# A change to a kernel

A Trainium2 kernel in raw Bass. Each change is traced through the code before it is run; then its result is given, and at the end why.

## The inputs

From the reference program:

~~~python
kernel_name = 'mk_seq_postln_d2_jaxref_r4_7ae0bc'
~~~

The reference program's inputs, by name, type and shape:

~~~text
L0_attn_x: float32 [2, 1024, 512]
L0_attn_cos: float32 [1024, 32]
L0_attn_sin: float32 [1024, 32]
L0_attn_Wq: float32 [512, 512]
L0_attn_Wk: float32 [512, 512]
L0_attn_Wv: float32 [512, 512]
L0_attn_Wo: float32 [512, 512]
L0_ffn_gate_up_packed: int32 [2816, 64]
L0_ffn_gate_up_scales: float16 [4, 2816]
L0_ffn_down_packed: int32 [512, 176]
L0_ffn_down_scales: float16 [11, 512]
L1_attn_Wq: float32 [32, 512]
L1_attn_Wk: float32 [32, 512]
L1_attn_Wog: float32 [512, 512]
L1_attn_Wig: float32 [512, 512]
L1_attn_Wo: float32 [512, 512]
L1_attn_g_norm_w: float32 [512]
L1_ffn_router_weight: float32 [512]
L1_ffn_router_bias: float32 [1]
L1_ffn_w1: float32 [512, 2048]
L1_ffn_b1: float32 [2048]
L1_ffn_w2: float32 [2048, 512]
L1_ffn_b2: float32 [512]
~~~

## The kernel

This version passes the check below. Parts that the changes do not touch are left out, as marked.

~~~python
from contextlib import ExitStack
import concourse.bass as bass
from concourse import mybir
F32 = mybir.dt.float32
F32R = mybir.dt.float32r
F16 = mybir.dt.float16
I32 = mybir.dt.int32
U16 = mybir.dt.uint16
ALU = mybir.AluOpType
ACT = mybir.ActivationFunctionType
AX = mybir.AxisListType
ds = bass.ds
P = 128
NB = 2
T = 1024
C = 512
KC = C // P
BLK = 512
TB = BLK // P
NBLK = NB * T // BLK
# ... lines 21 to 53 left out
class Constants:
    def __init__(self, nc, ctx):
        def sb(name, shape, dt=F32):
            return ctx.enter_context(nc.sbuf_tensor(name, shape, dt))
        self.ident = sb("ident", [P, P])
        self.ones = sb("ones", [P, P])
        self.before = sb("before", [P, P])
# ... lines 61 to 95 left out
class Carried:
    def __init__(self, nc, ctx):
# ... lines 98 to 100 left out
        ctx.enter_context(nc.sbuf_tensor("arena", [P, size // 4], F32))
        self.ps = ctx.enter_context(nc.psum_tensor("ps", [P, 8, 512], F32))
        put = self.put
# ... lines 104 to 117 left out
    def put(self, name, shape, at, dt=F32):
        return self.nc.alloc_sbuf_tensor_at(name, shape, dt, offset=self.at + int(at * 1024))
def linear_attention(nc, x_in, xT, wT, gu_packed, gu_scales, dn_packed, dn_scales, dn_parts, carried, const):
    ctx, sems = ExitStack(), []
    ctx.callback(clear_semaphores, nc, sems)
    with ctx:
        def sb(name, shape, dt=F32):
            return ctx.enter_context(nc.sbuf_tensor(name, shape, dt))
# ... lines 126 to 128 left out
        put = carried.put
# ... lines 130 to 170 left out
        ps = carried.ps
        KV, SMALL, PROJ, GROUP, ROWS_T = 0, 1, 4, 4, 0
# ... lines 173 to 433 left out
        def _(dve):
# ... lines 435 to 469 left out
            def kv_blocks(b):
# ... lines 471 to 475 left out
                dve.tensor_tensor(kv[b][:, :, :].rearrange("p g (h e) -> p g h e", e=DH),
                                  sums[:, :, 0:DH].unsqueeze(2).to_broadcast([P, KC, HG, DH]),
                                  mask.unsqueeze(1).to_broadcast([P, KC, HG, DH]), ALU.mult).then_inc(s_kvb, 1)
                dve.tensor_tensor(k_sum[b][:, :, PAD:PAD + SEL], sums[:, :, DH:DH + 1].to_broadcast([P, KC, HG]),
                                  mask[:, :, 0].unsqueeze(1).to_broadcast([P, KC, HG]), ALU.mult).then_inc(s_ks, 1)
# ... lines 481 to 492 left out
            def normalised(b, h, g):
                dve.wait_ge(s_bc, 2 * b + h + 1)
                dve.tensor_tensor(q[b][h][:, g, :], ps[:, GROUP + g, :], q[b][h][:, g, :], ALU.mult).then_inc(s_qs, 1)
# ... lines 496 to 501 left out
            def residual(b, t):
# ... lines 503 to 507 left out
                dve.tensor_tensor(r, ps[:, Y_BANK[b][t], :], r, ALU.add).then_inc(s_r, 1)
            def statistics(b, t):
# ... lines 510 to 517 left out
                dve.tensor_scalar(var[t % 2][:, :], mv[mv_of(b, t)][:, 1:2], LN_EPS, None, ALU.add).then_inc(s_var, 1)
# ... lines 519 to 526 left out
            dve.tensor_scalar(shift[:, :], lane[:, :], -1.0, 28.0, ALU.mult, ALU.add).then_inc(s_shift, 1)
# ... lines 528 to 611 left out
        def _(pool):
# ... lines 613 to 623 left out
            for i in range(NB * NT - 1):
# ... lines 625 to 631 left out
                pool.tensor_tensor(scale[:, :], var[i % 2][:, :], const.minus_half[:, 0:1], ALU.pow).then_inc(s_rstd, 1)
                if i < NB * NT - 2:
                    pool.wait_ge(s_rstd, i + 1)
                    pool.tensor_scalar(off[i % 2][:, :], mv[t % 3][:, 0:1], scale[:, :], -1.0, ALU.mult, ALU.mult).then_inc(s_shf, 1)
        @block.tensor
        def _(pe):
            def warm_up(count):
                pe.wait_ge(const.steps, 1)
                for _ in range(count):
                    pe.matmul(ps[:, 3, 0:P], const.ones[:, :], const.ones[:, :], start=True, stop=True)
            def tile_kv(b, n, weights=(WK, WV)):
                i = NT * b + n
                h, t = n // TB, n % TB
                bank = PROJ + 2 * (n % 2)
# ... lines 646 to 706 left out
            def normalisers(b, h):
# ... lines 708 to 713 left out
                for t in range(TB):
                    for g in range(KC):
                        ins = pe.matmul(ps[g * DH:(g + 1) * DH, SMALL, 0:P], k_sum[b][:, g, PAD - SEL * t:PAD - SEL * t + DH],
                                        q[b][h][:, g, t * P:(t + 1) * P], start=(t == 0), stop=(t == TB - 1), skip_group_check=True)
# ... lines 718 to 753 left out
            def transpose_rows(c):
# ... lines 755 to 757 left out
                for t in range(TB):
                    ins = pe.transpose(ps[:, ROWS_T, t * P:(t + 1) * P], x[0][:, t, c * P:(c + 1) * P], const.ident[:, :])
# ... lines 760 to 799 left out
class FinishRows:
    def __init__(self, nc, x, y, junk, const, sb, sem):
        self.x, self.y, self.junk, self.const = x, y, junk, const
        self.ss = sb("ss", [P, TB])
        self.ms = sb("fms", [P, TB])
# ... lines 805 to 811 left out
        self.s_ss = sem("squares_summed")
        self.s_ms = sem("mean_square_ready")
# ... lines 814 to 820 left out
    def take(self, act, b, t, y, s_dn):
        act.wait_ge(s_dn, IT * (b + 1))
        act.wait_ge(self.s_r, TB * b)
        act.activation(self.y[:, t, :], y, ACT.Copy).then_inc(self.s_ye, 1)
    def squares(self, act, b, tiles):
        act.wait_ge(self.s_ye, TB * (b + 1))
        act.wait_ge(self.s_ms, b)
        for t in tiles:
            act.wait_ge(self.s_ss, TB * b + t)
            act.activation(self.junk[:, :], self.y[:, t, :], ACT.Square, accum_out=self.ss[:, t:t + 1]).then_inc(self.s_ss, 1)
    def mean_square(self, dve, b):
        dve.wait_ge(self.s_ss, TB * b + TB)
        dve.tensor_scalar(self.ms[:, :], self.ss[:, :], 1.0 / C, RMS_EPS, ALU.mult, ALU.add).then_inc(self.s_ms, 1)
    def inverse_rms(self, pool, b):
        pool.wait_ge(self.s_ms, b + 1)
        pool.tensor_tensor(self.rms[:, :], self.ms[:, :], self.const.minus_half[:, :], ALU.pow).then_inc(self.s_rms, 1)
    def residual(self, dve, b, t):
# ... lines 838 to 840 left out
        dve.scalar_tensor_tensor(out=x[:, t, :], in0=self.y[:, t, :], scalar=self.rms[:, t:t + 1], in1=x[:, t, :],
                                 op0=ALU.mult, op1=ALU.add).then_inc(self.s_r, 1)
# ... lines 843 to 848 left out
    def variance(self, dve, b):
# ... lines 850 to 854 left out
        dve.tensor_scalar(self.var[:, :], self.mv[:, :, 1], LN_EPS, None, ALU.add).then_inc(self.s_var, 1)
    def inverse_std(self, pool, b):
        pool.wait_ge(self.s_var, b + 1)
        pool.tensor_tensor(self.rstd[:, :], self.var[:, :], self.const.minus_half[:, :], ALU.pow).then_inc(self.s_rstd, 1)
# ... lines 859 to 865 left out
    def normalise(self, dve, b, t):
# ... lines 867 to 869 left out
        dve.tensor_scalar(x[:, t, :], x[:, t, :], self.mv[:, t, 0:1], self.rstd[:, t:t + 1], ALU.subtract,
                          ALU.mult).then_inc(self.s_out, 1)
HALF = 64
DK = 32
DOWN = 2
GLA_EPS = 1e-5
# ... lines 876 to 879 left out
def feed_forward_to_end(nc, carried, dn_packed, dn_parts, wqkT, wogT, wigT, woT, norm_w, router_w, router_b, x3, score,
                        w1, b1, w2, b2, pairs, out, const):
    ctx, sems = ExitStack(), []
    ctx.callback(nc.clear_and_free_semaphores, sems)
    with ctx:
        def sb(name, shape, dt=F32):
            return ctx.enter_context(nc.sbuf_tensor(name, shape, dt))
# ... lines 887 to 891 left out
        REP = P // DK
        w_cols = [P, C, C, C]
        put = carried.put
# ... lines 895 to 918 left out
        p_lo = put("p_lo", [P, KC, BLK], 176, F32R)
        q_state = put("q_state", [P, TB, REP, DK], 72)
        k_end = put("k_end", [P, TB, DK], 74)
# ... lines 922 to 928 stand in the diff
        soft = put("soft", [P, TB, REP, DK], 194)
        decay = put("decay", [P, 4, TB, DK], 196)
        qx, qs, kx, ks = (put(name, [P, TB, DK], 198 + i / 2) for i, name in enumerate(("qx", "qs", "kx", "ks")))
        k_pair = put("k_pair", [P, TB, 2, DK], 200)
        q_pair = put("q_pair", [P, TB, 2, DK], 201)
# ... lines 934 to 942 left out
        dec = sb("dec", [P, TB])
        ms = sb("ms", [P, TB])
# ... lines 945 to 985 left out
        p_st = put("p_st", [P, 2, 6], 150 + 4 / 8)
        p_mv = [put(f"p_mv{i}", [P, 2, 2], 150 + (5 + i) / 8) for i in range(2)]
        p_var = [put(f"p_var{i}", [P, 2], 150 + (7 + i) / 8) for i in range(2)]
# ... lines 989 to 995 stand in the diff
        LATE_Y = 1
        s_nw = sem("norm_w_loaded")
        s_w = [sem(f"gw_loaded{i}") for i in range(NW)]
# ... lines 999 to 1021 left out
        s_ftt = sem("features_transposed")
        s_pt = sem("pairs_taken")
        s_qt = sem("queries_taken")
        s_a = sem("scores_done")
        s_at = sem("scores_masked")
        s_su = sem("state_update_done")
        s_s = sem("state_ready")
        s_two = sem("two_chunks_done")
        s_pz = sem("pair_rows_zeroed")
        s_o = sem("o_done")
# ... lines 1032 to 1034 left out
        s_ss = sem("o_squares_summed")
# ... lines 1036 to 1039 left out
        s_sg = sem("gsilu_done")
# ... lines 1041 to 1045 left out
        s_ms = sem("gmean_square_ready")
# ... lines 1047 to 1084 left out
        s_sb = sem("scores_taken")
        s_cnt = sem("counted")
# ... lines 1087 to 1120 left out
        rows = FinishRows(nc, x, y_sb, f_junk, const, sb, sem)
        block = ctx.enter_context(nc.Block())
        LAST = NBLK - 1
# ... lines 1124 to 1132 left out
        def qk_bank(n):
            return F if n else FG
        def token_bank(n):
            return TOK if n else FG + 1
        def tokens(n):
            if n == 0:
                return first_tokens[:, :, :]
            return ps[:, token_bank(n), :].rearrange("p (t f) -> p t f", t=TB)[:, :, 0:2 * DK]
        def gate_bank(n, m):
            return (0, 1, 2, AS)[m] if n == 0 else (Y, 0, Y, 1)[m]
        def out_at(n, j):
            return (3 + j % 2, slice((j // 2) * P, (j // 2 + 1) * P)) if n == 0 else (j, slice(0, P))
        def out_chunks(n):
            if n == 0:
                return ps[:, 3:5, 0:2 * P].rearrange("p a (h c) -> p h a c", c=P)
# ... lines 1148 to 1155 stand in the diff
            return FG + c if k <= NBLK + 1 else F
        NPL = NB * NT8 // 2
        NPB = NPL // NB
        PLAIN_0 = 2
# ... lines 1160 to 1171 left out
        def _(sp):
# ... lines 1173 to 1186 left out
            sp.dma_start(w_raw[WQK][:, :, 0:2 * DK], wqkT).then_inc(s_w[WQK], 16)
            sp.dma_start(w_raw[WQK][:, :, 2 * DK:P], wqkT).then_inc(s_w[WQK], 16)
# ... lines 1189 to 1199 left out
            sp.dma_start(rw_sb[:, :], router_w.to_broadcast([P, C])).then_inc(s_rw, 16)
            def chunk(n):
                kind, i = chunks[n]
                if n == 0:
# ... lines 1204 to 1210 stand in the diff
            def store(n):
                for t in range(TB):
                    sp.wait_ge(s_out, TB * n + t + 1)
                    sp.dma_start(x3[TB * n + t, :, :], x[n][:, t, :]).then_inc(s_sto[n], 16)
# ... lines 1215 to 1246 left out
        def _(act):
            def weight_high(i):
                act.wait_ge(s_w[i], 32 if i == WQK else 16)
                act.activation(w_hi[i][:, :, :], w_raw[i][:, :, :], ACT.Copy).then_inc(s_wh, 1)
            def x_high(k, c):
                act.wait_ge(s_tp, KC * (k - 1) + c + 1)
                act.activation(xt_hi[k % 2][:, c, :], ps[:, x_bank(k, c), :], ACT.Copy).then_inc(s_xth, 1)
            def down_values(j):
# ... lines 1255 to 1257 left out
                act.activation(dn_val[:, j - DN_SLOTS, :], nib[j - DN_SLOTS][:, :].bitcast(F16)[:, 1:2 * C:2], ACT.Copy,
                               scale=FP16_UNBIAS).then_inc(s_dv, 1)
            def first_group(b, j, part):
# ... lines 1261 to 1266 left out
                act.activation(acc[part][u // 2 % 2][:, :], ps[:, FG, :], ACT.Copy, scale=gu_scale[:, part * IT + j, 0:1]).then_inc(s_g0, 1)
# ... lines 1268 to 1273 left out
            def f_high(k):
                act.wait_ge(s_h, k + 1)
                act.wait_ge(s_dn, max(0, k - HS + 1))
                act.activation(f_hi[k % HS][:, :], f_sg[k % 2][:, :], ACT.Copy).then_inc(s_hh, 1)
            def take_qk(n):
                act.wait_ge(s_qk, n + 1)
                act.wait_ge(s_sum, n)
                act.activation(qk_f[:, :], ps[:, qk_bank(n), :], ACT.Copy).then_inc(s_qkf, 1)
            def take_first_tokens():
                act.wait_ge(s_tok, 1)
                act.activation(first_tokens[:, :, :], ps[:, token_bank(0), :].rearrange("p (t f) -> p t f", t=TB)[:, :, 0:2 * DK],
                               ACT.Copy).then_inc(s_tkc, 1)
            def exponentials(n):
                act.wait_ge(s_qx, n + 1)
                act.activation(kx[:, :, :], tokens(n)[:, :, DK:2 * DK], ACT.Exp, scale=-1.0).then_inc(s_ke, 1)
                act.activation(qx[:, :, :], qx[:, :, :], ACT.Exp).then_inc(s_qe, 1)
            def softplus(n):
# ... lines 1291 to 1294 left out
                act.activation(soft[:, :, :, :], kx[:, :, :].unsqueeze(2).to_broadcast([P, TB, REP, DK]), ACT.Ln, bias=1.0).then_inc(s_sp, 1)
            def decays(n):
                act.wait_ge(s_sum, n + 1)
                act.wait_ge(s_s, TB * n)
                act.activation(decay[:, :, :, :].rearrange("p a t d -> p (a t d)"), ps[:, qk_bank(n), :], ACT.Exp, scale=-1.0)
                act.activation(grow[:, :, :].rearrange("p t d -> p (t d)"), ps[:, qk_bank(n), 0:P], ACT.Exp)
                act.activation(dec[:, :], ps[:, token_bank(n), D_COL:D_COL + TB], ACT.Exp, scale=-1.0).then_inc(s_dec, 1)
            def take_pairs(n, t):
                i = TB * n + t
                act.wait_ge(s_ftt, i + 1)
                if n:
# ... lines 1306 to 1318 stand in the diff
                act.wait_ge(s_go, KC * n)
                act.wait_ge(s_of, TB * n)
                act.activation(chunks_of_tile(n, o_hi[:, :, t * P:(t + 1) * P]), out_chunks(n), ACT.Copy).then_inc(s_oh, 1)
            def silu(n, m):
# ... lines 1323 to 1326 left out
                elif m >= 2:
                    act.wait_ge(s_ss, TB * n + TB)
                act.activation(sg[m][:, :], ps[:, gate_bank(n, m), :], ACT.Silu).then_inc(s_sg, 1)
            def fold_norm_w(chunks_of_c):
                act.wait_ge(s_nw, 16)
                act.wait_ge(s_w[WO], 16)
                for c in chunks_of_c:
                    act.activation(w_hi[WO][:, c, :], w_raw[WO][:, c, :], ACT.Copy, scale=nw[:, c:c + 1]).then_inc(s_fold, 1)
            def p_high(n, m):
                act.wait_ge(s_p, KC * n + m + 1)
                act.wait_ge(s_y, TB * n)
                act.activation(p_hi[:, m, :], sg[m][:, :], ACT.Copy).then_inc(s_ph, 1)
            def upper_half(n):
# ... lines 1340 to 1353 left out
                act.activation(m_hi[n][:, :, :], raw(n), ACT.Copy).then_inc(m_wh, 1)
# ... lines 1355 to 1358 left out
            def take_scores(b, bank):
                act.wait_ge(s_bc, b + 1)
                act.activation(scores[b][:, :].rearrange("p (a n) -> p a n", a=2), ps[:, bank:bank + 2, :], ACT.Copy).then_inc(s_sb, 1)
            def selected_high(b):
                for c in range(KC):
                    act.wait_ge(m_tp, KC * b + c + 1)
                    act.activation(mxt_hi[:, c, :], ps[:, H + c, :], ACT.Copy).then_inc(m_xth, 1)
            for b in range(NBLK):
                for j in range(IT):
# ... lines 1368 to 1389 left out
                    else:
                        act.activation(late_y[:, :], ps[:, LATE_Y, :], ACT.Copy).then_inc(s_ly, 1)
# ... lines 1392 to 1409 left out
            for n in range(NBLK):
# ... lines 1411 to 1454 left out
                if n == 2:
                    take_scores(0, BC)
# ... lines 1457 to 1467 left out
            for b in range(NB):
                if b:
                    selected_high(b)
                for j in range(FT + 1):
                    if j < FT:
# ... lines 1473 to 1479 left out
                        act.activation(h_hi[j % HS][:, :], h[j % 2][:, :], ACT.Copy).then_inc(m_hh, 1)
# ... lines 1481 to 1489 left out
            for t in range(TB - 1):
# ... lines 1491 to 1493 left out
                act.activation(m_shift[:, t:t + 1], m_neg[:, t:t + 1], ACT.Copy, scale=m_rstd[:, t:t + 1]).then_inc(m_sf, 1)
# ... lines 1495 to 1498 left out
        def _(dve):
# ... lines 1500 to 1508 left out
            def late_rows(u):
                r = x[LAST][:, TB - 1, :]
                if u == 12:
                    r = x[LAST][:, TB - 2, :]
                    dve.tensor_scalar(r, r, carried.last_mv[:, 0:1], carried.last_rstd[:, :], ALU.subtract, ALU.mult).then_inc(s_late, 1)
                elif u == 9:
                    dve.wait_ge(s_ly, 1)
                    dve.tensor_tensor(r, late_y[:, :], r, ALU.add).then_inc(s_late, 1)
# ... lines 1517 to 1519 left out
                elif u == 11:
# ... lines 1521 to 1524 left out
                    dve.tensor_scalar(carried.late_var[:, :], carried.late_mv[:, 1:2], LN_EPS, None, ALU.add).then_inc(s_late, 1)
                elif u == 15:
                    dve.wait_ge(s_lrstd, 1)
                    dve.tensor_scalar(r, r, carried.late_mv[:, 0:1], carried.late_rstd[:, :], ALU.subtract, ALU.mult).then_inc(s_late, 1)
# ... lines 1529 to 1533 left out
            def groups(b, j, part):
                u = unit(b, j, part)
                a = acc[part][u // 2 % 2]
                for c in range(1, KC):
# ... lines 1538 to 1542 left out
                    dve.scalar_tensor_tensor(out=a[:, :], in0=ps[:, FG + c, :], scalar=gu_scale[:, part * IT + j, c:c + 1],
                                             in1=a[:, :], op0=ALU.mult, op1=ALU.add).then_inc(s_acc, 1)
# ... lines 1545 to 1547 left out
            def folded_low(chunks_of_c):
                for c in chunks_of_c:
                    dve.wait_ge(s_fold, c + 1)
                    ins = dve.scalar_tensor_tensor(out=w_lo[WO][:, c, :], in0=w_raw[WO][:, c, :], scalar=nw[:, c:c + 1],
                                                   in1=w_hi[WO][:, c, :].bitcast(F32), op0=ALU.mult, op1=ALU.subtract)
                if c == KC - 1:
                    ins.then_inc(s_wl, 1)
            def q_shift(n):
# ... lines 1556 to 1559 left out
                dve.tensor_reduce(q_max[:, :], tokens(n)[:, :, 0:DK], AX.X, ALU.max).then_inc(s_qm, 1)
                dve.wait_ge(s_qm, n + 1)
                dve.tensor_tensor(qx[:, :, :], tokens(n)[:, :, 0:DK], q_max[:, :].unsqueeze(2).to_broadcast([P, TB, DK]),
                                  ALU.subtract).then_inc(s_qx, 1)
            def k_plus_one(n):
                dve.wait_ge(s_ke, n + 1)
                dve.tensor_scalar(kx[:, :, :], kx[:, :, :], 1.0, None, ALU.add).then_inc(s_k1, 1)
# ... lines 1567 to 1572 left out
            def q_normalise(n):
                dve.wait_ge(s_qe, n + 1)
                dve.tensor_reduce(q_sum[:, :], qx[:, :, :], AX.X, ALU.add).then_inc(s_qn, 1)
# ... lines 1576 to 1578 left out
                dve.tensor_tensor(qs[:, :, :], qx[:, :, :], q_inv[:, :].unsqueeze(2).to_broadcast([P, TB, DK]), ALU.mult).then_inc(s_qn, 1)
            def softmax_and_sigmoid(n):
                q_shift(n)
                k_sigmoid(n)
                q_normalise(n)
            def copies(v):
                return v.unsqueeze(2).to_broadcast([P, TB, REP, DK])
# ... lines 1586 to 1592 stand in the diff
                for a in range(2):
                    half = slice(a * HALF, (a + 1) * HALF)
                    dve.tensor_tensor(q_pair[half, :, a, :], qs[half, :, :], decay[half, 0, :, :], ALU.mult)
            def query_copies(n):
                dve.tensor_tensor(q_state[:, :, :, :], copies(qs[:, :, :]), copies(decay[:, 2, :, :]), ALU.mult)
            def key_copies(n):
                dve.tensor_tensor(k_end[:, :, :], ks[:, :, :], decay[:, 3, :, :], ALU.mult).then_inc(s_ft, 1)
# ... lines 1600 to 1604 left out
            def mask(n, t):
                i = TB * n + t
                dve.wait_ge(s_a, i + 1)
                if i >= 2:
                    dve.wait_ge(s_o, i - 1)
# ... lines 1610 to 1624 stand in the diff
                dve.tensor_tensor(chunks_of_tile(n, o_lo[:, :, t * P:(t + 1) * P]), out_chunks(n),
                                  chunks_of_tile(n, o_hi[:, :, t * P:(t + 1) * P].bitcast(F32)), ALU.subtract).then_inc(s_ol, 1)
# ... lines 1627 to 1633 stand in the diff
                dve.wait_ge(s_of, TB * n + TB)
                dve.tensor_tensor(sg[m][:, :], sg[m][:, :], o_f[:, m, :], ALU.mult).then_inc(s_p, 1)
            def third_p_low(n):
                dve.wait_ge(s_ph, KC * n + 4)
# ... lines 1638 to 1642 left out
            def residual(n, t):
# ... lines 1644 to 1647 left out
                dve.scalar_tensor_tensor(out=x[n][:, t, :], in0=ps[:, y_bank(n, t), :], scalar=rms[n % 2][:, t:t + 1], in1=x[n][:, t, :],
                                         op0=ALU.mult, op1=ALU.add).then_inc(s_r, 1)
# ... lines 1650 to 1652 left out
            def variance(n):
# ... lines 1654 to 1658 left out
                dve.tensor_scalar(var[:, :], mv[:, :, 1], LN_EPS, None, ALU.add).then_inc(s_var, 1)
            def normalise(n):
                dve.wait_ge(s_rstd, n + 1)
                for t in range(TB):
                    dve.tensor_scalar(x[n][:, t, :], x[n][:, t, :], mv[:, t, 0:1], rstd[:, t:t + 1], ALU.subtract,
                                      ALU.mult).then_inc(s_out, 1)
            def router(n):
# ... lines 1666 to 1672 left out
                for t in range(TB):
                    dve.wait_ge(s_dot, TB * n + t)
                    dve.tensor_tensor_reduce(out=router_junk[:, :], in0=x[n][:, t, :], in1=rw_sb[:, :], scale=1.0, scalar=0.0,
                                             op0=ALU.mult, op1=ALU.add, accum_out=dot[:, t:t + 1]).then_inc(s_dot, 1)
                dve.wait_ge(s_dot, TB * n + TB)
                dve.tensor_scalar(score[:, TB + TB * n:TB + TB * (n + 1)], dot[:, :], rb_sb[:, 0:1], None, ALU.add).then_inc(s_sc, 1)
# ... lines 1679 to 1681 left out
            def diagonals(b):
# ... lines 1683 to 1689 left out
                dve.tensor_tensor(diag[b][:, :, :], const.ident[:, :].unsqueeze(1).to_broadcast([P, NT8, P]),
                                  routed[:, tiles].unsqueeze(2).to_broadcast([P, NT8, P]), ALU.mult).then_inc(s_diag, 1)
            def rank(b, t):
                k = (3 * NT8 - 1) * b + max(0, 3 * t - 1)
                s_t = routed[:, NT8 * b + t:NT8 * b + t + 1]
                if t == 0:
                    dve.wait_ge(s_sb, b + 1)
# ... lines 1697 to 1702 left out
                for a, (lo, hi, op) in enumerate(todo):
                    dve.tensor_scalar(junk[:, lo:hi], scores[b][:, lo:hi], s_t, None, op, ALU.add,
# ... lines 1705 to 1708 left out
                dve.scalar_tensor_tensor(out=junk_own[:, :], in0=scores[b][:, t * P:(t + 1) * P], scalar=s_t, in1=const.before[:, :],
                                         op0=ALU.is_equal, op1=ALU.mult, accum_out=counts[:, 2, t:t + 1]).then_inc(s_cnt, 1)
                k += 1
                dve.wait_ge(s_cnt, k)
                dve.scalar_tensor_tensor(out=row[b][:, t:t + 1], in0=counts[:, 0, t:t + 1], scalar=counts[:, 1, t:t + 1],
                                         in1=counts[:, 2, t:t + 1], op0=ALU.add, op1=ALU.add).then_inc(s_row, 1)
# ... lines 1715 to 1718 left out
            def plain_statistics(k):
# ... lines 1720 to 1729 left out
                dve.tensor_scalar(p_var[k % 2][:, :], p_mv[k % 2][:, :, 1], LN_EPS / 4, None, ALU.add).then_inc(s_pvar, 1)
            def plain_normalise(k):
                dve.wait_ge(s_prstd, k + 1)
                w = m_raw[k % SLOTS]
                for t in range(2):
                    dve.tensor_scalar(w[:, t, :], w[:, t, :], p_mv[k % 2][:, t, 0:1], p_rstd[k % 2][:, t:t + 1], ALU.subtract,
                                      ALU.mult).then_inc(s_pout, 1)
            def selected_residual(b):
                dve.wait_ge(m_tp, KC * b + KC)
                for t in range(TB):
                    dve.tensor_scalar(xsel[b][:, t, :], xsel[b][:, t, :], 2.0, None, ALU.mult).then_inc(m_b2, 1)
                for t in range(TB):
                    dve.wait_ge(m_b2, 2 * TB * b + t + 1)
                    dve.scalar_tensor_tensor(out=xsel[b][:, t, :], in0=b2_sb[:, :], scalar=sel[b][:, t, 1:2], in1=xsel[b][:, t, :],
                                             op0=ALU.mult, op1=ALU.add).then_inc(m_b2, 1)
            def add_outputs(b):
                for t in range(TB):
                    dve.wait_ge(m_yt, TB * b + t + 1)
                    dve.wait_ge(m_b2, 2 * TB * b + TB + t + 1)
                    dve.scalar_tensor_tensor(out=xsel[b][:, t, :], in0=ps[:, MY + t, :], scalar=sel[b][:, t, 1:2], in1=xsel[b][:, t, :],
                                             op0=ALU.mult, op1=ALU.add).then_inc(m_r, 1)
# ... lines 1751 to 1753 left out
            def finish_selected(t):
# ... lines 1755 to 1757 left out
                dve.scalar_tensor_tensor(out=x_, in0=ps[:, MY + t, :], scalar=sel[1][:, t, 1:2], in1=x_, op0=ALU.mult, op1=ALU.add).then_inc(m_r, 1)
# ... lines 1759 to 1766 left out
                dve.tensor_scalar(m_var[:, t:t + 1], m_mv[:, t, 1:2], LN_EPS, None, ALU.add).then_inc(m_vr, 1)
                if t < TB - 1:
                    dve.tensor_scalar(m_neg[:, t:t + 1], m_mv[:, t, 0:1], -1.0, None, ALU.mult).then_inc(m_ng, 1)
            def normalise_selected(t):
                x_ = xsel[1][:, t, :]
                dve.wait_ge(m_rs, t + 2)
                dve.tensor_scalar(x_, x_, m_mv[:, t, 0:1], m_rstd[:, t:t + 1], ALU.subtract, ALU.mult).then_inc(m_out, 1)
# ... lines 1774 to 1932 left out
        def _(pool):
            def join_o(n, t):
# ... lines 1935 to 1938 left out
                pool.tensor_tensor(o_f[:, :, tile], o_hi[:, :, tile].bitcast(F32), o_lo[:, :, tile].bitcast(F32), ALU.add).then_inc(s_of, 1)
            def sum_squares(n, t):
# ... lines 1941 to 1943 left out
                if i >= 2:
                    pool.wait_ge(s_ss, i - 1)
                pool.tensor_tensor(q[:, :, :], o_f[:, :, t * P:(t + 1) * P], o_f[:, :, t * P:(t + 1) * P], ALU.mult).then_inc(s_osq, 1)
                pool.wait_ge(s_osq, i + 1)
                pool.tensor_tensor(q[:, 0:2, :], q[:, 0:2, :], q[:, 2:4, :], ALU.add).then_inc(s_osh, 1)
                pool.wait_ge(s_osh, i + 1)
                pool.tensor_tensor(q[:, 0, :], q[:, 0, :], q[:, 1, :], ALU.add).then_inc(s_osc, 1)
            def inverse_rms(n):
                pool.wait_ge(s_ms, n + 1)
                if n >= 2:
                    pool.wait_ge(s_r, TB * (n - 1))
                pool.tensor_tensor(rms[n % 2][:, :], ms[:, :], const.minus_half[:, :], ALU.pow).then_inc(s_rms, 1)
            def inverse_std(n):
                pool.wait_ge(s_var, n + 1)
                pool.tensor_tensor(rstd[:, :], var[:, :], const.minus_half[:, :], ALU.pow).then_inc(s_rstd, 1)
# ... lines 1959 to 1975 left out
            def plain_rstd(k):
                pool.wait_ge(s_pvar, k + 1)
                pool.tensor_tensor(p_rstd[k % 2][:, :], p_var[k % 2][:, :], const.minus_half[:, 0:2], ALU.pow).then_inc(s_prstd, 1)
            def selected_rstd():
                pool.wait_ge(m_vr, 1)
                pool.tensor_tensor(m_rstd[:, :], m_var[:, :], const.minus_half[:, :], ALU.pow).then_inc(m_rs, 1)
# ... lines 1982 to 2012 left out
            def down_weights(j):
# ... lines 2014 to 2017 left out
                pool.tensor_tensor(dn_hi[:, j, :], dn_val[:, j % DN_SLOTS, :], scale_hi[i][:, :], ALU.mult).then_inc(s_dh, 1)
                pool.tensor_tensor(dn_lo[:, j, :], dn_val[:, j % DN_SLOTS, :], scale_lo[i][:, :], ALU.mult).then_inc(s_dl, 1)
            def product(k):
                pool.wait_ge(s_fsg, k + 1)
                pool.wait_ge(s_acc, 3 * (2 * k + 1) + 3)
                pool.tensor_tensor(f_sg[k % 2][:, :], f_sg[k % 2][:, :], acc[1][k % 2][:, :], ALU.mult).then_inc(s_h, 1)
# ... lines 2024 to 2027 left out
            for b in range(NBLK):
                for j in range(IT):
# ... lines 2030 to 2035 left out
                    if b == 0 and j == 5:
                        pool.wait_ge(s_late, 4)
                        pool.tensor_tensor(carried.late_rstd[:, :], carried.late_var[:, :], const.minus_half[:, 0:1], ALU.pow).then_inc(s_lrstd, 1)
                    if b and j == (ROWS_LAST if b == LAST else ROWS) + TB - 1:
                        rows.inverse_std(pool, b - 1)
            pool.wait_ge(s_ftt, 1)
            for u in range(2):
                pool.memset(pair_t[u][2 * DK:P, :, :], 0.0).then_inc(s_pz, 1)
# ... lines 2044 to 2094 left out
        def _(pe):
# ... lines 2096 to 2146 left out
            def transpose_x(k, c):
# ... lines 2148 to 2150 left out
                elif k > NBLK:
                    i = TB * (k - NBLK - 1) + c
                    pe.wait_ge(s_pt, i + 1)
                    pe.wait_ge(s_qt, i + 1)
                    if c == 0:
                        pe.wait_ge(rows.s_out, TB * (k - NBLK + 1))
                for t in range(TB):
                    ins = pe.transpose(ps[:, x_bank(k, c), t * P:(t + 1) * P], x[k % NBLK][:, t, c * P:(c + 1) * P], const.ident[:, :])
                ins.then_inc(s_tp, 1)
            def project_qk(n):
                pe.wait_ge(s_xtl, KC * (NBLK + n))
                pe.wait_ge(s_qt, TB * n)
                pe.wait_ge(s_pt, TB * n)
# ... lines 2164 to 2170 left out
            def outputs_left(i):
                pe.wait_ge(s_ol, i)
            def transpose_qk(n):
                pe.wait_ge(s_qkf, n + 1)
                outputs_left(TB * n)
                if n == 0:
                    bank_left(unit(LAST, FRONT_TOK, 1), 1)
                for t in range(TB):
                    ins = pe.transpose(ps[:, token_bank(n), t * P:(t + 1) * P], qk_f[:, t * P:(t + 1) * P], const.ident[:, :])
                ins.then_inc(s_tok, 1)
            def gate_sums(n):
# ... lines 2182 to 2185 left out
                for a, m in enumerate((const.within, const.to_half, const.upto, const.before)):
                    pe.matmul(ps[:, qk_bank(n), a * P:(a + 1) * P], m[:, :], soft[:, :, 0, :], start=True, stop=True)
                for t in range(TB):
                    ins = pe.matmul(ps[:, token_bank(n), D_COL + t:D_COL + t + 1], soft[:, t, :, :].rearrange("p r d -> p (r d)"),
                                    const.ones[:, 0:1], start=True, stop=True)
                ins.then_inc(s_sum, 1)
            def transpose_features(n, t):
                i = TB * n + t
                pe.wait_ge(s_ft, n + 1)
                pe.wait_ge(s_pt, i)
                pe.wait_ge(s_qt, i)
                if 0 < n < LAST:
                    pe.wait_ge(s_xtl, KC * (NBLK + n) + t)
                if i == 0:
                    pe.wait_ge(s_acc, 3 * unit(NBLK, 0, 0))
# ... lines 2201 to 2227 stand in the diff
            def outputs(n, t):
                i = TB * n + t
                first = n % 2 == 0 and t == 0
                pe.wait_ge(s_at, i + 1)
                outputs_left(i)
                if not first:
                    pe.wait_ge(s_qt, i + 1)
                    pe.wait_ge(s_s, i)
                if i == 0:
# ... lines 2237 to 2242 stand in the diff
                        ins = pe.matmul(ps[:, bank, cols], x[n][:, t, j * P:(j + 1) * P], at[t % 2][:, :], start=True, stop=first)
                    if not first:
                        if n == 0 and 2 in chunks_of_o:
                            pe.wait_ge(s_two, t)
# ... lines 2247 to 2261 stand in the diff
                    if m == 0:
                        pe.wait_ge(s_wl, 2)
# ... lines 2264 to 2270 stand in the diff
                elif m == 2:
                    pe.wait_ge(s_sg, k - 1)
                else:
                    outputs_left(TB * n + TB)
# ... lines 2275 to 2296 left out
                                         w_hi[WO][:, c, :], w_lo[WO][:, c, :], c == 0, c == KC - 1)
                if c == KC - 1:
                    ins.then_inc(s_y, 1)
            def out_bank_left(n, t):
# ... lines 2301 to 2311 stand in the diff
            def selected_transposes(b):
                pe.wait_ge(s_sel, 16 * TB * (b + 1))
                if b == 0:
                    outputs_left(TB * NBLK)
                    pe.wait_ge(s_s, TB * NBLK)
                    pe.wait_ge(s_ms, NBLK)
                for c in range(KC):
                    if b:
                        pe.wait_ge(m_g, FT * b - KC + c + 1)
                    for t in range(TB):
                        ins = pe.transpose(ps[:, H + c, t * P:(t + 1) * P], xsel[b][:, t, c * P:(c + 1) * P], const.ident[:, :])
# ... lines 2323 to 2335 left out
            def down(b, j):
# ... lines 2337 to 2341 left out
                if b == 0 and j == 0:
                    pe.wait_ge(s_sb, NB)
# ... lines 2344 to 2360 left out
                if j == FT - 1:
                    ins.then_inc(m_yt, 1)
            def broadcast_scores(b, bank):
# ... lines 2364 to 2370 stand in the diff
                    ins = pe.matmul(ps[:, bank + a, :], const.ones[:, :], diag[b][:, 4 * a:4 * a + 4, :].rearrange("p a n -> p (a n)"),
                                    start=True, stop=True)
                ins.then_inc(s_bc, 1)
# ... lines 2374 to 2402 left out
            for n in range(NBLK):
                for t in range(TB):
                    if t == 0:
                        transpose_features(n, 0)
                    early = 2 if t == 0 else 0
# ... lines 2408 to 2414 stand in the diff
                    if 0 < n < LAST:
                        transpose_x(NBLK + n + 1, t)
                    if early and n:
# ... lines 2418 to 2451 left out
                if n == 2:
                    broadcast_scores(0, BC)
# ... lines 2454 to 2488 left out
def transformer_two_layers(nc, x, xT, wqT, wkT, wvT, woT, gu_packed, gu_scales, dn_packed, dn_scales,
# ... lines 2490 to 2497 left out
    with ExitStack() as ctx:
        const = Constants(nc, ctx)
        score = ctx.enter_context(nc.sbuf_tensor("score", [P, TB + NB * NT8], F32))
        carried = Carried(nc, ctx)
        linear_attention(nc, tiles(x), contracted(xT), [contracted(w) for w in (wkT, wvT, wqT, woT)],
                         gu_packed.rearrange("(k w) o -> w k o", w=P // NIB), gu_scales, dn_packed, dn_scales, dn_parts, carried, const)
        feed_forward_to_end(nc, carried, dn_packed, dn_parts,
                            contracted(wqkT), contracted(wogT), contracted(wigT), contracted(wo1T), norm_w, router_w, router_b, x3, score,
                            contracted(w1), b1, contracted(w2), b2, pairs, tiles(out), const)
# ... lines 2507 to 2544 left out
~~~

## The check

Each version is built for the chip and then run in the instruction-level simulator with its race detector on. The run must end, and the outputs must be finite and agree with the reference within bounds. A version can fail by a data race, a semaphore race, a deadlock, NaN or inf, wrong values, a read of memory that it has not written, or a refusal by the build. The simulator fills memory that was never written with NaN and refuses most reads of bytes that still belong to an earlier tile. The race detector takes semaphore waits and drains, with what follows from them, as order. Queue order serves between TensorE's matmuls and transposes, except in the row-tile case below; on another engine it does not order a compute instruction's write after an earlier compute instruction's read, whatever the distance. It also counts as data races, when nothing orders them, two engines on one PSUM bank and 32-partition quadrant, reads included; two matmuls from different row tiles of one tiling mode into one bank and quadrant; and two Pool instructions in which different Q7 cores both read or both write the same 16 partitions, the cores being counted from each operand's start partition. A wait on an engine's compute instruction covers its earlier compute instructions. Most reads of SBUF or PSUM bytes last written under another tensor's name are refused, padding included.

## Change 1, to the kernel above

~~~diff
--- before.py
+++ after.py
@@ -922,7 +922,7 @@
         pair_t = [put(f"pair_t{i}", [P, 2, P], 150 + i) for i in range(2)]
         q_rows = [put(f"q_rows{i}", [P, P], 148 + i / 2) for i in range(2)]
         at = [put(f"gat{i}", [P, P], 149 + i / 2) for i in range(2)]
-        state = [put(f"state{i}", [P, P], 104 + i / 2) for i in range(2)]
+        state = [put(f"state{i}", [P, P], 104 + i / 2) for i in range(TB)]
         sq = [put(f"o_squares{i}", [P, KC, P], at_) for i, at_ in enumerate((184, 102))]
         qk_f = put("qk_f", [P, BLK], 194)
         first_tokens = put("first_tokens", [P, TB, 2 * DK], 192)
@@ -989,7 +989,8 @@
         p_rstd = [put(f"p_rstd{i}", [P, 2], 150 + (9 + i) / 8) for i in range(2)]
         m_filler = sb("mfiller", [P, 1])
         ps = carried.ps
-        TOK, Y, F, AS, BC, OT = 3, 4, 5, 6, 6, 7
+        TOK, Y, F, AS, BC, UP = 3, 4, 5, 6, 6, 7
+        SQ_COL = 256
         D_COL = 128
         MY, H = 0, 4
         FY, FG = 0, 4
@@ -1148,8 +1149,8 @@
             return ps[:, 0:4, 0:P]
         def chunks_of_tile(n, tile):
             return tile.rearrange("p (h a) c -> p h a c", a=2) if n == 0 else tile
-        def feature_bank(n, t):
-            return OT if n == 0 and t == 0 else F
+        def square_bank(n):
+            return 2 if n else Y
         def y_bank(n, t):
             return 2 + t % 2 if n == LAST else Y
         def x_bank(k, c):
@@ -1204,7 +1205,8 @@
                     sp.wait_ge(s_sto[1], 16 * TB)
                     sp.wait_ge(s_dot, TB * 2)
                 elif n == 2:
-                    sp.wait_ge(s_su, TB * NBLK)
+                    sp.wait_ge(s_su, NBLK)
+                    sp.wait_ge(s_ftt, TB * NBLK)
                 elif n >= SLOTS:
                     lower_done(sp, n - SLOTS)
                 sp.dma_start(raw(n), w1[:, :, 256 * i:256 * (i + 1)] if kind == W1 else w2[:, 2 * i:2 * i + 2, :]).then_inc(m_w[n % SLOTS], 16)
@@ -1306,13 +1308,13 @@
                     act.wait_ge(s_pl, KC * n - 2)
                 if i >= 2:
                     act.wait_ge(s_o, i - 1)
-                act.activation(pair_t[t % 2][0:2 * DK, :, :].rearrange("d a n -> d (a n)"), ps[0:2 * DK, feature_bank(n, t), 0:2 * P], ACT.Copy).then_inc(s_pt, 1)
+                act.activation(pair_t[t % 2][0:2 * DK, :, :].rearrange("d a n -> d (a n)"), ps[0:2 * DK, F, 0:2 * P], ACT.Copy).then_inc(s_pt, 1)
             def take_queries(n, t):
                 i = TB * n + t
                 act.wait_ge(s_ftt, i + 1)
                 if i >= 2:
                     act.wait_ge(s_o, i - 1)
-                act.activation(q_rows[t % 2][:, :], ps[:, feature_bank(n, t), 2 * P:3 * P], ACT.Copy).then_inc(s_qt, 1)
+                act.activation(q_rows[t % 2][:, :], ps[:, F, 2 * P:3 * P], ACT.Copy).then_inc(s_qt, 1)
             def o_high(n, t):
                 i = TB * n + t
                 act.wait_ge(s_o, i + 1)
@@ -1586,7 +1588,7 @@
             def key_pairs(n):
                 dve.wait_ge(s_dec, n + 1)
                 dve.wait_ge(s_qn, 3 * n + 3)
-                dve.wait_ge(s_su, TB * n)
+                dve.wait_ge(s_su, n)
                 dve.tensor_tensor(k_pair[:, :, 0, :], ks[:, :, :], grow[:, :, :], ALU.mult)
                 dve.tensor_tensor(k_pair[:, :, 1, :], ks[:, :, :], decay[:, 1, :, :], ALU.mult)
             def query_pairs(n):
@@ -1610,15 +1612,15 @@
                 dve.tensor_tensor(at[t % 2][:, :], ps[:, AS, P:2 * P], const.upto[:, :], ALU.mult).then_inc(s_at, 1)
             def next_state(n, t):
                 i = TB * n + t
-                dve.wait_ge(s_su, i + 1)
-                dve.wait_ge(s_a, i + 1)
-                dve.wait_ge(s_o, i)
+                new = ps[:, UP, t * P:(t + 1) * P]
+                dve.wait_ge(s_su, n + 1)
+                dve.wait_ge(s_o, max(0, i - TB + 2))
                 if n % 2 == 0 and t == 0:
-                    dve.tensor_copy(state[t % 2][:, :], ps[:, AS, 0:P]).then_inc(s_s, 1)
+                    dve.tensor_copy(state[0][:, :], new).then_inc(s_s, 1)
                 else:
                     dve.wait_ge(s_s, i)
-                    dve.scalar_tensor_tensor(out=state[t % 2][:, :], in0=state[1 - t % 2][:, :], scalar=dec[:, t:t + 1],
-                                             in1=ps[:, AS, 0:P], op0=ALU.mult, op1=ALU.add).then_inc(s_s, 1)
+                    dve.scalar_tensor_tensor(out=state[t][:, :], in0=state[t - 1][:, :], scalar=dec[:, t:t + 1],
+                                             in1=new, op0=ALU.mult, op1=ALU.add).then_inc(s_s, 1)
             def o_low(n, t):
                 i = TB * n + t
                 dve.wait_ge(s_oh, i + 1)
@@ -1627,7 +1629,7 @@
             def mean_square(n):
                 dve.wait_ge(s_ss, TB * n + TB)
                 dve.wait_ge(s_rms, n)
-                dve.tensor_scalar(ms[:, :], ps[:, OT, 0:TB], 1.0 / C, GLA_EPS, ALU.mult, ALU.add).then_inc(s_ms, 1)
+                dve.tensor_scalar(ms[:, :], ps[:, square_bank(n), SQ_COL:SQ_COL + TB], 1.0 / C, GLA_EPS, ALU.mult, ALU.add).then_inc(s_ms, 1)
             def gated(n, m):
                 k = KC * n + m
                 dve.wait_ge(s_sg, k + 1)
@@ -2201,27 +2203,27 @@
                     pe.wait_ge(s_xtl, KC * (NBLK + 1))
                 elif i == 1:
                     pe.wait_ge(rows.s_ye, TB * NBLK)
-                F = feature_bank(n, t)
                 pe.transpose(ps[0:2 * DK, F, 0:P], k_pair[:, t, :, :].rearrange("p a d -> p (a d)"), const.ident[:, :])
                 pe.transpose(ps[0:2 * DK, F, P:2 * P], q_pair[:, t, :, :].rearrange("p a d -> p (a d)"), const.ident[:, :])
                 pe.transpose(ps[:, F, 2 * P:3 * P], q_state[:, t, :, :].rearrange("p r d -> p (r d)"), const.ident[:, :]).then_inc(s_ftt, 1)
-            def update(n, t):
-                i = TB * n + t
-                pe.wait_ge(s_s, i)
-                pe.wait_ge(s_at, i)
-                if n == 1 and t == 0:
-                    pe.wait_ge(s_sg, KC)
-                if n == LAST and t == 0:
+            def updates(n):
+                pe.wait_ge(s_s, TB * n)
+                if n == LAST:
                     pe.wait_ge(s_sb, 1)
-                for j in range(KC):
-                    ins = pe.matmul(ps[j * DK:(j + 1) * DK, AS, 0:P], k_end[:, t, :], x[n][:, t, j * P:(j + 1) * P],
-                                    start=True, stop=True, skip_group_check=True)
+                for t in range(TB):
+                    for j in range(KC):
+                        ins = pe.matmul(ps[j * DK:(j + 1) * DK, UP, t * P:(t + 1) * P], k_end[:, t, :], x[n][:, t, j * P:(j + 1) * P],
+                                        start=True, stop=True, skip_group_check=True)
                 ins.then_inc(s_su, 1)
             def scores(n, t):
                 i = TB * n + t
                 pe.wait_ge(s_pt, i + 1)
                 pe.wait_ge(s_at, i)
                 pe.wait_ge(s_dec, n + 1)
+                if n == 1 and t == 0:
+                    pe.wait_ge(s_sg, KC)
+                elif n == LAST and t == 0:
+                    pe.wait_ge(s_sb, 1)
                 if i < 2:
                     pe.wait_ge(s_pz, i + 1)
                 pe.matmul(ps[:, AS, P:2 * P], pair_t[t % 2][:, 0, :], pair_t[t % 2][:, 1, :], start=True, stop=True).then_inc(s_a, 1)
@@ -2237,6 +2239,7 @@
                     pe.wait_ge(rows.s_ye, TB * NBLK)
                 elif t == 0:
                     pe.wait_ge(s_sg, KC * n)
+                    pe.wait_ge(s_ms, n)
                 for chunks_of_o in ((0, 1), (2, 3)) if n == 0 else (range(KC),):
                     for j in chunks_of_o:
                         bank, cols = out_at(n, j)
@@ -2247,15 +2250,15 @@
                         for j in chunks_of_o:
                             bank, cols = out_at(n, j)
                             d = slice(j * DK, (j + 1) * DK)
-                            ins = pe.matmul(ps[:, bank, cols], state[1 - t % 2][d, :], q_rows[t % 2][d, :], start=False, stop=True)
+                            ins = pe.matmul(ps[:, bank, cols], state[(t - 1) % TB][d, :], q_rows[t % 2][d, :], start=False, stop=True)
                         if n == 0 and 0 in chunks_of_o:
                             ins.then_inc(s_two, 1)
                 ins.then_inc(s_o, 1)
             def total_squares(n, t):
                 i = TB * n + t
                 pe.wait_ge(s_osc, i + 1)
-                pe.wait_ge(s_ms, n)
-                pe.matmul(ps[:, OT, t:t + 1], sq[t % 2][:, 0, :], const.ones[:, 0:1], start=True, stop=True).then_inc(s_ss, 1)
+                outputs_left(min(i + 2, TB * n + TB))
+                pe.matmul(ps[:, square_bank(n), SQ_COL + t:SQ_COL + t + 1], sq[t % 2][:, 0, :], const.ones[:, 0:1], start=True, stop=True).then_inc(s_ss, 1)
             def gate_x(n, m, chunks_of_c=range(KC)):
                 k = KC * n + m
                 if n == 0:
@@ -2264,7 +2267,6 @@
                     if m < 3:
                         pe.wait_ge(rows.s_ye, TB * LAST + m + 1)
                     else:
-                        pe.wait_ge(s_s, TB)
                         pe.wait_ge(s_at, TB)
                 elif m == 0:
                     pe.wait_ge(s_r, TB * n)
@@ -2301,11 +2303,13 @@
                 i = TB * n + t
                 if n == 0 and t == 0:
                     pe.wait_ge(s_wl, 4)
+                    pe.wait_ge(s_ms, 1)
                 pe.wait_ge(s_r, max(i - 1, TB * n) if n == LAST else i)
                 if t == 0 and n < LAST:
                     pe.wait_ge(s_sg, KC * n + 3)
                 elif t == 0:
                     outputs_left(TB * NBLK)
+                    pe.wait_ge(s_ms, NBLK)
             def project_out(n, t):
                 out_bank_left(n, t)
                 project_chunks(n, t, range(KC))
@@ -2364,7 +2368,7 @@
                 pe.wait_ge(s_diag, b + 1)
                 if b == 0:
                     outputs_left(TB * LAST)
-                    pe.wait_ge(s_ms, LAST)
+                    pe.wait_ge(s_s, TB * LAST)
                 else:
                     pe.wait_ge(s_r, TB * NBLK)
                 for a in range(2):
@@ -2408,7 +2412,8 @@
                     if early and n:
                         out_bank_left(n - 1, 0)
                         project_chunks(n - 1, 0, range(early))
-                    update(n, t)
+                    if t == 0:
+                        updates(n)
                     if early and n == 0:
                         gate_x(0, 0, range(early))
                     scores(n, t)
~~~

### Trace

1. Hunks in order.
- `state`: two tiles become TB = 4, at 104, 104.5, 105 and 105.5 KiB.
- `OT` becomes `UP` (bank 7); `SQ_COL = 256` is new.
- `feature_bank` goes; `square_bank(n)` is 4 for n = 0, otherwise 2.
- Chunk 2 waits `s_su` 4 and `s_ftt` 16.
- `take_pairs`, `take_queries` and the feature transposes always use bank F = 5.
- `key_pairs` waits `s_su` n.
- `next_state` reads bank 7, column block t, writes `state[t]`, and has new waits.
- `mean_square` reads the square bank.
- `updates(n)` does all four tiles with one `s_su` increment; `scores` takes over the `s_sg` and `s_sb` waits.
- `outputs` waits `s_ms` n and reads `state[(t - 1) % TB]`.
- `total_squares` waits on `s_ol` and writes columns 256 to 259.
- `gate_x(0, 3)` loses its `s_s` wait; `out_bank_left` gains `s_ms` waits; `broadcast_scores` trades `s_ms` for `s_s`; the loop calls `updates` at t = 0 only.

2. State space. Each tile is 128 x 4 = 512 bytes per partition, so the list spans 104 to 106 KiB. `sq[1]` is 2 KiB at 102 and ends at 104. No printed `put` lies in 105 to 106; left-out lines could hold one, and that is not guessed at.

3. Is `state[t]` overwritten while still needed? Tile i is written over the value of i - 4, whose PE reader is outputs(i - 3). That completion makes `s_o` = i - 2, exactly `i - TB + 2`. For i = 4 the wait is 2, and outputs(1) read `state[0]`. For i = 15 the wait is 13, and outputs(12) read `state[3]`. The DVE reader of the old value is next_state(i - 3), covered in the else branch by `s_s` i. The copy branch at i = 8 has no `s_s` wait, and the reader of `state[0]` there is next_state(5). It waits `s_su` 3, and updates(2) waited `s_s` 8, which closes it. At i = 4, `state[t - 1]` is `state[-1]`, the fourth tile, matching `(0 - 1) % 4`.

4. Bank 7. In `updates`, four t by four j give [32, 128] outputs at partitions 0/32/64/96, columns 0 to 511, one bank. Each `start=True` clears bits, not data, and nothing there accumulates, so earlier columns survive (the Trainium skill, PSUM page). DVE reads after `s_su` n + 1, which follows the last matmul. The next write waits `s_s` 4(n + 1). Before n = 0, the bank was group bank FG + 3 and x_bank(5, 3). transpose_features(0, 0), earlier on PE, waits the final `s_acc` and `s_xtl` 20. Each operand suits its engine: DVE takes one PSUM tensor input.

5. `updates` reads `k_end` and `x[n]` for all t early. `s_ft` n + 1 comes with transpose_features(n, 0), and `key_copies` writes all of `k_end`. `x[n]` is transposed whole before project_qk(n), so all its rows are ready.

6. `key_pairs(n)` now waits only for updates(n - 1), issued at t = 0. Can it overwrite `k_pair` while features(n - 1, 3) read it? It also waits `s_dec` n + 1. decays(n) waits `s_sum` n + 1, and gate_sums(n) follows project_qk(n), which waits `s_pt` 4n and `s_qt` 4n. take_pairs(n - 1, 3) waited `s_ftt` 4n. For n = 1 the chain reaches `s_ftt` 4, so all four reads are done. `q_pair` and `q_state` follow by the same chain; `k_end` follows by `s_su` n.

7. Chunk 2. The old `s_su` 16 covered both feature transposes and updates. Now `s_su` 4 covers `k_end` reads at 74 and `s_ftt` 16 covers `q_state` reads at 72. The exact range of raw(2) is in left-out lines.

8. Bank 5 for features(0, 0). Its earlier holders include group bank FG + 1, the tokens of n = 0 and the `D_COL` sums. take_first_tokens precedes the `dec` activation on ACT, whose `s_dec` is awaited by key_pairs before `s_ft`. The group bank is covered by the final `s_acc`, and x_bank(5, 1) by `s_xtl` 20. Features(0, 1) wait `s_pt` 1 and `s_qt` 1. No reader is left unordered.

9. Bank 6. `scores` waits `s_at` i, so mask has read. At n = 1 `s_sg` 4 covers silu of gate_bank(0, 3) = 6; at LAST `s_sb` 1 covers take_scores. gate_x(0, 3) needs only `s_at` 4, since state data has left bank 6. The broadcast writes 6 and 7: outputs(2, 3) waited `s_at` 12, and the new `s_s` 12 covers bank 7. The dropped `s_ms` guarded a square bank that is no longer 7.

10. Square columns. For n = 0 outputs fill banks 3 and 4, columns 0 to 255; squares use 256 to 259 of bank 4. For n >= 1 outputs fill columns 0 to 127 of bank 2. A square's `start=True` clears output bits, but every output group opens and closes inside `outputs`, so no partial sum is lost. Conversely, an output's start leaves square data intact.

11. Does total_squares(n, t) collide with a reader of the output? It waits `s_ol` i + 2. For i = 5 that is 7, meaning o_low(6) and, through `s_oh`, o_high(6) have read. Placed between outputs(t + 1) and outputs(t + 2), this is exact. Placed before outputs(t + 1), it would hang; placed after outputs(t + 2), it would race. The calls lie in left-out lines. For t = 3 the bound is 4n + 4, already implied by `s_osc`. `sum_squares` waiting `s_ss` i - 1 allows exactly a one-tile lag, consistent with the exact placement.

12. mean_square readers. For n = 0 the next writer of bank 4 is project_out(0, 0), which waits `s_ms` 1, the early half included because `out_bank_left` precedes it. For n = 1 and 2 the next writer of bank 2 is outputs(n + 1, 0), waiting `s_ms` n + 1. For LAST it is y_bank 2, waiting `s_ms` 4. outputs(1, 0) into bank 2 also follows silu(0, 2) by `s_sg` 4.

13. Can the new `s_ms` waits hang? mean_square(n - 1) needs total_squares(n - 1, 3) and `s_rms` n - 1, both from earlier work. A hang could come if DVE queued block n masks or next states before mean_square(n - 1); that order is left out.

14. `s_s` now implies less of `s_o`. decays(n) waits `s_s` 4n before overwriting `decay`, `grow` and `dec`. The readers of their block n - 1 values are DVE instructions before next_state(n - 1, 3) or that one itself. selected_transposes separately waits `outputs_left(16)`, `s_s` 16 and `s_ms` 4.

15. Forecast: no printed line shows a fault. The riskiest new access is the square matmul in an output bank, closed by `outputs_left(min(i + 2, TB * n + TB))`, while the weakened `s_su` on `k_pair` closes through `s_dec` and project_qk's `s_pt`. Remaining doubt lies in unseen call order and in 105 to 106 KiB. The version is expected to pass.

Verdict before the run: it passes the check (chance of passing: 77 in 100).

### Result

The version passed the check. It also gave the right result on a Trainium2 chip.

## Why change 1 passed

A near version failed with a data race:

~~~text
RaceCondition: Single-core race (core 0)
READ(q_state_2942) without proper synchronization with prior op WRITE(mw_raw2_3007) that updates mw_loaded2 to 16, but this READ only waited on mw_loaded2 >= 0 since its last clear or decrement (2 increments before that are not counted). The prior op is SDMA packets on HWDGE queue of SP (qSPDynamicHW) engines 0,1,2,3,4,5,6,7,8,9,10,11,12,13,14,15 (#166 on engine 0).
[cut]
~~~

From that version to this one:

~~~diff
--- before.py
+++ after.py
@@ -1207,4 +1207,5 @@
                 elif n == 2:
                     sp.wait_ge(s_su, NBLK)
+                    sp.wait_ge(s_ftt, TB * NBLK)
                 elif n >= SLOTS:
                     lower_done(sp, n - SLOTS)
~~~

Moving all updates of a block to t = 0 makes `s_su` an earlier signal. Before, `sp.wait_ge(s_su, TB * NBLK)` wanted 16, and the last update followed transpose_features(LAST, 3) on the TensorE queue, so it also covered that block's reads of `q_state`. Now `s_su` reaches NBLK = 4 in `updates(LAST)`, while the feature transposes for t = 1, 2 and 3 are still to come. Each of them reads `q_state`, which sits at 72 KiB.

`sp.wait_ge(s_ftt, TB * NBLK)` restores the order. The transpose of `q_state` itself carries `.then_inc(s_ftt, 1)`, so 16 means that the last one has completed before the chunk 2 load starts.

The near version lacks only that line. Its message names READ(q_state) against WRITE(mw_raw2), a DMA on SP's queue that raises `mw_loaded2` to 16. That is the chunk 2 load landing on `q_state` bytes with nothing ordering it after the reads. The address of `mw_raw2` is not printed; the overlap comes from the message. The deciding rule, that the race detector takes semaphore waits as order, comes from the check's description.

The trace in hindsight. The forecast was right. Step 7 decided it: `s_su` 4 covers the `k_end` reads, and `s_ftt` 16 covers the `q_state` reads at 72. It left the range of raw(2) open; the near version's message settles that this load reaches `q_state`. Steps 2, 11 and 13 left doubts on unprinted lines: what lies in 105 to 106 KiB, where total_squares is called, and the DVE order before `mean_square`. The pass shows no fault from them in this version. Step 15 named the square matmul as the riskiest new access and held that `k_pair` closes; the pass shows no fault in either, though no near version shown isolates them.

To carry over. When work moves earlier on TensorE and its semaphore is also what a DMA waits on before reusing memory, list every read of that memory the old count covered, and check that each read still after the new increment is ordered before the DMA in another way, as the one wait on `s_ftt` does here for all three.
